# A change to a kernel

A Trainium2 kernel in raw Bass. Each change is traced through the code before it is run; then its result is given, and at the end why.

## The inputs

From the reference program:

~~~python
kernel_name = 'mk_seq_postln_d1_jaxref_r8_92af12'
~~~

The reference program's inputs, by name, type and shape:

~~~text
L0_attn_x: float32 [8, 1024, 128]
L0_attn_gamma: float32 [128]
L0_attn_beta: float32 [128]
L0_attn_f_in_w: float32 [512, 128]
L0_attn_f_conv_w: float32 [256, 1, 4]
L0_attn_f_conv_b: float32 [256]
L0_attn_f_xproj_w: float32 [40, 256]
L0_attn_f_dt_w: float32 [256, 8]
L0_attn_f_dt_b: float32 [256]
L0_attn_f_A_log: float32 [256, 16]
L0_attn_f_D: float32 [256]
L0_attn_f_out_w: float32 [128, 256]
L0_attn_b_in_w: float32 [512, 128]
L0_attn_b_conv_w: float32 [256, 1, 4]
L0_attn_b_conv_b: float32 [256]
L0_attn_b_xproj_w: float32 [40, 256]
L0_attn_b_dt_w: float32 [256, 8]
L0_attn_b_dt_b: float32 [256]
L0_attn_b_A_log: float32 [256, 16]
L0_attn_b_D: float32 [256]
L0_attn_b_out_w: float32 [128, 256]
L0_ffn_Wg: float32 [128, 8]
L0_ffn_bg: float32 [8]
L0_ffn_W0: float32 [8, 128, 512]
L0_ffn_b0: float32 [8, 512]
L0_ffn_W1: float32 [8, 128, 512]
L0_ffn_b1: float32 [8, 512]
L0_ffn_W2: float32 [8, 512, 128]
L0_ffn_b2: float32 [8, 128]
~~~

## The kernel

This version passes the check below. Parts that the changes do not touch are left out, as marked.

~~~python
from contextlib import ExitStack
import concourse.bass as bass
import numpy as np
from concourse import mybir
F32 = mybir.dt.float32
BF16 = mybir.dt.bfloat16
ALU = mybir.AluOpType
ACT = mybir.ActivationFunctionType
AX_X = mybir.AxisListType.X
EXP_LN_TABLES = "natural_log_exp_and_others"
B, L, D = 8, 1024, 128
P = 128
DI = 2 * D
NH = DI // P
N = 16
TAPS = 4
R = 8
CH = 512
NC = L // CH
BLK = L // P
CB = CH // P
NSEG = 2 * NC
STEPS = NSEG * N
# ... lines 24 to 31 stand in the diff
XR = 3 * BC + R
DIRS = ("f_", "b_")
C_SLOTS = 4
PREPARE = {0: ("u", 0), 1: ("u", 1), 8: ("xdbl", 0), 9: ("rest", 0),
           10: ("dt", 0), 11: ("dt", 1), 12: ("low", 0), 13: ("dtu", 0)}
Z_SLOTS = {6: 1, 23: 2, 38: 3, 53: 0}
FINISH = {1: ("gate", 0), 2: ("turn", 0), 3: ("turn", 1), 4: ("out", 0), 5: ("residual", 0)}
# ... lines 39 to 56 stand in the diff
    if local in FINISH:
        name, i = FINISH[local]
        tiles.append((name, (seg - 1) // NSEG, (seg - 1) % NSEG, i))
    if local in PREPARE:
        name, i = PREPARE[local]
        tiles.append((name, (seg + 1) // NSEG, (seg + 1) % NSEG, i))
        if name == "xdbl":
# ... lines 64 to 81 stand in the diff
        events.append(("z", 0 if s else 1, s, 0))
    if r == 0 and 0 <= u < UNITS:
        events.append(("gates", -1, u))
    if k in Z_SLOTS:
        s = Z_SLOTS[k]
        later.append(("z", 0 if s else 1, s, 1))
# ... lines 88 to 114 stand in the diff
    with ExitStack() as ctx:
        def sb(name, shape, dt=F32):
            return ctx.enter_context(nc.sbuf_tensor(name, shape, dt))
        def psum(name, shape, dt=F32):
            return ctx.enter_context(nc.psum_tensor(name, shape, dt))
        def sem(name):
            return ctx.enter_context(nc.semaphore(name))
        ident = sb("ident", [P, P])
        flip = sb("flip", [P, P])
        pick = sb("pick", [3 * BC, BC], BF16)
        prio = sb("prio", [P, E])
# ... lines 126 to 134 left out
        d_skip = sb("d_skip", [P, 2, NH])
        out_w = sb("out_w", [P, 2, NH, D])
        gamma = sb("gamma", [P, 1])
# ... lines 138 to 149 stand in the diff
        mean = sb("mean", [P, BLK])
        apart = sb("apart", [P, BLK])
        rstd = sb("rstd", [P, BLK])
        var = sb("var", [P, BLK])
        newton = sb("newton", [P, BLK])
        xnT = sb("xnT", [P, 2, TAPS - 1 + L])
        uc = sb("uc", [P, NH, CH])
        gate = sb("gate", [P, 2, CB, DI])
        parts = sb("parts", [3 * BC, 2, CH], BF16)
        rest = sb("rest", [P, CH])
# ... lines 160 to 163 left out
        du = sb("du", [P, NH, CH])
        decay = sb("decay", [P, 4, NH, CH])
        c_rep = sb("c_rep", [P, C_SLOTS, CH])
        drive = sb("drive", [P, 2, NH, CH])
        state = sb("state", [P, 4, NH, CH])
# ... lines 169 to 181 stand in the diff
        gap = sb("gap", [P, BLK])
        ratio = sb("ratio", [P, BLK])
# ... lines 184 to 198 stand in the diff
        stats_ready, var_ready, log_ready, root_ready = sem("stats_ready"), sem("var_ready"), sem("log_ready"), sem("root_ready")
        scratch_ready, scratch_free, chain = sem("scratch_ready"), sem("scratch_free"), sem("chain")
        xn_ready, taps_ready, uc_ready = sem("xn_ready"), sem("taps_ready"), sem("uc_ready")
        hi_ready, rest_ready, mid_ready, parts_ready = sem("hi_ready"), sem("rest_ready"), sem("mid_ready"), sem("parts_ready")
        exp_ready, soft_ready, dt_ready = sem("exp_ready"), sem("soft_ready"), sem("dt_ready")
        dtu_ready, du_ready = sem("dtu_ready"), sem("du_ready")
        b_ready, rows_stored = sem("b_ready"), sem("rows_stored")
        c_loaded = [sem(f"c_loaded_{i}") for i in range(C_SLOTS)]
        decay_ready, drive_ready, scan_ready = sem("decay_ready"), sem("drive_ready"), sem("scan_ready")
        summed_rows = sem("summed_rows")
# ... lines 209 to 218 stand in the diff
        def tile_wait(eng, b, tile):
            wait(eng, scratch_ready, tile_count(b, tile))
        def left_wait(eng, b, tile):
            wait(eng, scratch_free, tile_count(b, tile))
        def last_count(b, k):
            s, n = divmod(k, N)
            d, c = divmod(s, NC)
            return b * 2 * (NC - 1) * N + (d * (NC - 1) + c) * N + n + 1
# ... lines 227 to 232 left out
        for i, d in enumerate(DIRS):
# ... lines 234 to 243 left out
            ]
            for c in range(3):
                mamba_loads.append((xproj[:, i, :, c * BC:(c + 1) * BC],
# ... lines 247 to 257 stand in the diff
            sp.sem_inc(stored, 16)
            sp.dma_start(xn[:], x_rows[0]).then_inc(x_loaded, 16)
            for dst, src in mamba_loads:
                sp.dma_start(dst, src).then_inc(mamba_loaded, 16)
# ... lines 262 to 268 stand in the diff
                        s = arg[0]
                        sp.wait_ge(hi_ready, q * NSEG + s + 1)
                        if q * NSEG + s >= 2:
# ... lines 272 to 281 left out
                    elif name == "res_load" and b > 0:
                        sp.wait_ge(x1_ready, b)
                        sp.dma_start(res[:], x_rows[b]).then_inc(res_loaded, 16)
                    elif name == "xn_load":
                        tile_wait(sp, b, ("xnT", 1, 0, 2 * NC - 1))
# ... lines 287 to 295 stand in the diff
            claimed = []
            def claim(b):
                wait(pe, scratch_free, before(b, lambda i: len(tiles_of(i))) + len(claimed))
                claimed.append(b)
# ... lines 300 to 322 left out
            def scratch_tile(b, q, name, s, i):
# ... lines 324 to 364 left out
                elif name == "out":
                    claim(b)
                    for j in range(CB):
                        for h in range(NH):
                            mm = pe.matmul(scratch[:, j * D:(j + 1) * D], y_turn[:, h, j * P:(j + 1) * P],
                                           out_w[:, d, h, :], start=(h == 0), stop=(h == NH - 1))
                elif name == "x1T":
                    if i == 0:
# ... lines 373 to 420 stand in the diff
                    elif name == "sum":
                        sum_states(b, b + off, *arg)
# ... lines 423 to 434 stand in the diff
            iterations(iteration)
        @block.scalar
        def _(act):
# ... lines 438 to 448 left out
            def root(b, event):
                nth = before(b, lambda i: len(norms_of(i))) + norms_of(b).index(event)
                act.wait_ge(var_ready, nth + 1)
                act.activation(rstd[:], var[:], ACT.Ln).then_inc(log_ready, 1)
# ... lines 453 to 472 stand in the diff
                                   bias=beta[:], scale=gamma[:]).then_inc(scratch_free, 1)
                elif name == "u":
                    wait(act, dtu_ready, q * NSEG + s)
                    act.activation(uc[:, i, :], scratch[:], ACT.Identity,
                                   bias=conv_b[:, d, i:i + 1]).then_inc(scratch_free, 1)
# ... lines 478 to 489 left out
                elif name == "dt":
# ... lines 491 to 494 left out
                    if i == NH - 1:
                        left_wait(act, b, event)
                        act.activation(dt[:, s % 2], dt[:, s % 2], ACT.Exp, scale=-1.0).then_inc(exp_ready, 1)
                        act.wait_ge(exp_ready, q * NSEG + s + 1)
                        act.activation(dt[:, s % 2], dt[:, s % 2], ACT.Ln, bias=1.0).then_inc(soft_ready, 1)
# ... lines 500 to 506 stand in the diff
                    act.activation(x1T[:, i * CH:(i + 1) * CH], scratch[:], ACT.Copy).then_inc(scratch_free, 1)
# ... lines 508 to 517 stand in the diff
                for event in events_of(b):
                    name, off, *arg = event
                    if name == "decay":
                        decays(b + off, *arg)
                    elif name == "spread":
                        root(b, event)
                    elif name == "mid":
                        s = arg[0]
                        act.wait_ge(rest_ready, (b + off) * NSEG + s + 1)
                        act.activation(parts[BC:2 * BC, s % 2, :], rest[BC:2 * BC, :], ACT.Copy)
                        act.activation(mid[2 * BC:, :], rest[2 * BC:3 * BC, :], ACT.Copy).then_inc(mid_ready, 1)
                    elif name == "comb":
                        act.wait_ge(gap_ready, b + off + 1)
# ... lines 531 to 538 stand in the diff
            act.wait_ge(a_ready, 1)
            act.activation(a_neg[:], a_exp[:], ACT.Copy, scale=-1.0).then_inc(a_ready, 1)
            act.wait_ge(a_ready, 2)
# ... lines 542 to 570 stand in the diff
                if which == 0:
                    dve.wait_ge(x_loaded, 16 * (q + 1))
# ... lines 573 to 601 stand in the diff
                ins.then_inc(done, 1)
            def drive_step(q, k):
# ... lines 604 to 622 left out
            def times_u(q, s):
# ... lines 624 to 627 left out
                wait(dve, summed, q * STEPS + N * (s - 1) + 1)
                for h in range(NH):
                    ins = dve.tensor_scalar(du[:, h, :], uc[:, h, :], d_skip[:, s // NC, h:h + 1], None, ALU.mult)
# ... lines 631 to 686 stand in the diff
                    if name == "drive":
                        drive_step(q, *arg)
# ... lines 689 to 718 left out
                    elif name == "residual":
# ... lines 720 to 725 left out
                        dve.scalar_tensor_tensor(res[:, at:at + CB, :], res[:, at:at + CB, :], 1.0 if d else 2.0,
                                                 rest[:].rearrange("p (i e) -> p i e", i=CB), ALU.mult,
                                                 ALU.add).then_inc(summed_rows, 1)
                    elif name == "best":
# ... lines 730 to 744 stand in the diff
                dve.tensor_tensor(in_u[:, i], taps(i).rearrange("p e t -> p t e"),
                                  in_w[:, i:i + 1, 0:DI].to_broadcast([P, TAPS, DI]), ALU.mult).then_inc(taps_ready, 1)
# ... lines 747 to 769 left out
    rows = _np.arange(3 * BC)[:, None] % BC == _np.arange(BC)[None, :]
# ... lines 771 to 782 left out
~~~

## The check

Each version is built for the chip and then run in the instruction-level simulator with its race detector on. The run must end, and the outputs must be finite and agree with the reference within bounds. A version can fail by a data race, a semaphore race, a deadlock, NaN or inf, wrong values, a read of memory that it has not written, or a refusal by the build. The simulator fills memory that was never written with NaN and refuses most reads of bytes that still belong to an earlier tile. The race detector takes semaphore waits and drains, with what follows from them, as order. Queue order serves between TensorE's matmuls and transposes, except in the row-tile case below; on another engine it does not order a compute instruction's write after an earlier compute instruction's read, whatever the distance. It also counts as data races, when nothing orders them, two engines on one PSUM bank and 32-partition quadrant, reads included; two matmuls from different row tiles of one tiling mode into one bank and quadrant; and two Pool instructions in which different Q7 cores both read or both write the same 16 partitions, the cores being counted from each operand's start partition. A wait on an engine's compute instruction covers its earlier compute instructions. Most reads of SBUF or PSUM bytes last written under another tensor's name are refused, padding included.

## Change 1, to the kernel above

~~~diff
--- before.py
+++ after.py
@@ -24,8 +24,13 @@
 E = 8
 HID = 512
 HB = HID // P
-UNITS = NC * E
-SUBS = UNITS * HB
+TILES = 2 * BLK + E - 1
+UNITS = (TILES + 1) // 2
+SLOTS = TILES * P
+RING = 6
+TILE_DMAS = 5
+ROWS3 = 3 * HB
+BIAS = 3 * P
 EPS = 1e-5
 NEG = -3.0e38
 BC = 2 * N
@@ -39,18 +44,22 @@
 NEXT_NORM = {17: ("stats", 0), 18: ("spread", 0), 20: ("normal", 0), 29: ("xnT", 0), 30: ("xnT", 1),
              45: ("xnT", 2), 46: ("xnT", 3)}
 ROUTE = {6: ("stats", 1), 7: ("spread", 1), 8: ("normal", 1), 9: ("x1T", 0), 10: ("logits", 0), 11: ("best", 0),
-         12: ("comb", 0), 13: ("combT", 0), 14: ("b2", 0)}
-SECOND = ("x1T", "combT", "b2")
-OUT_NORM = {61: ("stats", 2), 62: ("spread", 2), 63: ("normal", 2)}
-FFN_FROM = 11
-SP_EVENTS = {2: ("store", -2), 12: ("res_load", 0), 52: ("xn_load", 2)}
+         12: ("comb", 0), 13: ("rank", 0)}
+SECOND = ("x1T",)
+OUT_NORM = {5: ("combine", 0), 9: ("stats", 2), 10: ("spread", 2), 12: ("normal", 2)}
+SCATTER = {15: 0, 16: 4, 17: 8, 18: 12}
+GATHER = {0: 0, 1: 4, 2: 8, 3: 12}
+FFN_FROM = 23
+SP_EVENTS = {14: ("store", -2), 12: ("res_load", 0), 52: ("xn_load", 2)}
 def slot_events(k):
     def at(step):
         return step // STEPS, step % STEPS
     seg, local = divmod(k, N)
     u, r = divmod(k - FFN_FROM, 3)
     events = [("c_load", *at(k + 3)), ("decay", *at(k + 2))]
-    hidden = [("hidden", -1, u * HB + j) for j in ((), (0, 1), (2, 3))[r] if 0 <= u < UNITS]
+    if k in GATHER:
+        events += [("gather", -2, GATHER[k] + j) for j in range(4)]
+    hidden = [("hidden", -1, 2 * u + j) for j in ((), (0,), (1,))[r] if 0 <= 2 * u + j < TILES]
     events += hidden
     events += [("drive", *at(k + 1)), ("scan", 0, k), ("sum", *at(k - 2))]
     tiles = []
@@ -64,18 +73,24 @@
             tiles.append(("rows_store", (seg + 1) // NSEG, (seg + 1) % NSEG, 0))
         if name == "dt" and i == 0:
             tiles.append(("mid", (seg + 1) // NSEG, (seg + 1) % NSEG, 0))
-    for table, off in ((NEXT_NORM, 1), (ROUTE, -1), (OUT_NORM, -1)):
+    for table, off in ((NEXT_NORM, 1), (ROUTE, -1), (OUT_NORM, -2)):
         if k in table:
             tiles.append((table[k][0], off, 0, table[k][1]))
     events += tiles
     if k in SP_EVENTS:
         events.append(SP_EVENTS[k])
-    for du, j in ((), ((-1, 2), (-1, 3)), ((0, 0), (0, 1)))[r]:
-        if 0 <= u + du < UNITS:
-            events.append(("down", -1, (u + du) * HB + j))
-    events += [("product",) + e[1:] for e in hidden]
-    if r == 1 and 0 <= u - 1 < UNITS:
-        events.append(("add", -1, u - 1))
+    if k in SCATTER:
+        events += [("scatter", -1, SCATTER[k] + j) for j in range(4)]
+    ahead, rest = divmod(k - FFN_FROM + 4, 3)
+    if rest == 0:
+        events += [("tile_load", -1, i) for i in (2 * ahead, 2 * ahead + 1) if 0 <= i < TILES]
+    if r == 0 and 0 <= u - 1 < UNITS:
+        events.append(("down", -1, u - 1))
+    if r == 1 and u == UNITS:
+        events.append(("y_last", -1))
+    if r == 2 and 0 <= u + 1 < UNITS:
+        events.append(("xT", -1, u + 1))
+    events += [("hg",) + e[1:] for e in hidden]
     later = [(e[0], e[1], e[2], 1) for e in tiles if e[0] in SECOND]
     if k in Z_SLOTS:
         s = Z_SLOTS[k]
@@ -88,27 +103,20 @@
     events.append(("b_row", *at(k + 2)))
     return events + later
 ITERATION = [e for k in range(STEPS) for e in slot_events(k)]
-SCRATCH_TILES = ("u", "z", "xdbl", "dt", "turn", "out", "xnT", "x1T", "logits", "combT", "b2")
-LINKS = {"spread": 2, "normal": 4, "stats": 0, "best": 12, "comb": 5}
+SCRATCH_TILES = ("u", "z", "xdbl", "dt", "turn", "out", "xnT", "x1T", "logits", "rank")
 def events_of(b):
-    return [e for e in ITERATION if not isinstance(b, int) or 0 <= b + e[1] < B]
+    return [e for e in ITERATION if 0 <= b + e[1] < B]
 def before(b, count):
-    if isinstance(b, int):
-        return sum(count(i) for i in range(-1, b))
-    return before(1, count) + (b - 1) * count(1)
+    return sum(count(i) for i in range(-1, b))
 def tiles_of(b):
     return [e for e in events_of(b) if e[0] in SCRATCH_TILES]
 def norms_of(b):
     return [e for e in events_of(b) if e[0] == "spread"]
 def iterations(do):
-    for b in range(-1, B + 1):
+    for b in range(-1, B + 2):
         do(b)
-FFN = [("g", HB * e[2] + j) if e[0] == "gates" else ("h", e[2]) for e in ITERATION
-       if e[0] in ("gates", "hidden") for j in range(HB if e[0] == "gates" else 1)]
-FFN_AT = {t: i for i, t in enumerate(FFN)}
-HG_SLOTS = 4
-FFN_BANKS = 3
-assert len(FFN) == 2 * SUBS
+def tiles_in(u):
+    return [i for i in (2 * u, 2 * u + 1) if i < TILES]
 def build(nc, a, out):
     x_rows = a["x"].rearrange("b (c p) d -> b p c d", p=P)
     out_rows = out.rearrange("b (c p) d -> b p c d", p=P)
@@ -138,12 +146,15 @@
         beta = sb("beta", [P, 1])
         wg = sb("wg", [P, E])
         bg = sb("bg", [P, E])
-        w0 = sb("w0", [P, E, HID])
-        w1 = sb("w1", [P, E, HID])
-        w2 = sb("w2", [P, E, HB, D])
-        b0 = sb("b0", [P, E, HB])
-        b1 = sb("b1", [P, E, HB])
-        b2 = sb("b2", [E, D])
+        b0 = sb("b0", [P, E * HB])
+        b1 = sb("b1", [P, E * HB])
+        ones = sb("ones", [P, P], BF16)
+        earlier = sb("earlier", [P, P], BF16)
+        which = sb("which", [ROWS3, HB * P], BF16)
+        steps = sb("steps", [P, BLK])
+        ones_f = sb("ones_f", [P, E])
+        tile_no = sb("tile_no", [P, TILES])
+        wide = sb("wide", [P, HB * P], BF16)
         xn = sb("xn", [P, BLK, D])
         res = sb("res", [P, BLK, D])
         stats = sb("stats", [P, BLK, 6])
@@ -169,13 +180,11 @@
         last = sb("last", [P, N, NH])
         one = sb("one", [P, NH])
         y_turn = du
-        x1 = sb("x1", [P, BLK, D])
-        x1T = sb("x1T", [P, L])
+        x1 = sb("x1", [P, 2, BLK, D])
         logits = sb("logits", [P, BLK, E])
         work = sb("work", [P, BLK, E])
         first = sb("first", [P, BLK, E])
         second = sb("second", [P, BLK, E])
-        comb = sb("comb", [P, BLK, E])
         m1 = sb("m1", [P, BLK])
         m2 = sb("m2", [P, BLK])
         vmax = sb("vmax", [P, BLK])
@@ -184,15 +193,40 @@
         wsum = sb("wsum", [P, BLK])
         weight1 = sb("weight1", [P, BLK])
         weight2 = sb("weight2", [P, BLK])
-        combT = uc[0:E].rearrange("e h t -> e (h t)")
-        g_act = sb("g_act", [P, 2, HB, CH])
-        hg = sb("hg", [P, HG_SLOTS, CH])
+        chosen = sb("chosen", [P, BLK, E], BF16)
+        over = sb("over", [P, E, BLK])
+        ntiles = sb("ntiles", [P, E])
+        ends = sb("ends", [P, E])
+        begins = sb("begins", [P, E])
+        passed = sb("passed", [P, TILES, E])
+        expert_f = sb("expert_f", [P, TILES])
+        expert = sb("expert", [P, TILES], mybir.dt.int32)
+        place = sb("place", [P, BLK, E])
+        slots_f = sb("slots_f", [P, 2, BLK])
+        slots = sb("slots", [P, 2 * BLK], mybir.dt.uint32)
+        w0 = sb("w0", [P, RING, HID])
+        w1 = sb("w1", [P, RING, HID])
+        w2 = sb("w2", [P, RING, HB, D])
+        bias = sb("bias", [ROWS3, RING, BIAS], BF16)
+        raw = sb("raw", [E * HB, BIAS])
+        cut = sb("cut", [E * HB, 3, BIAS], BF16)
+        xs = sb("xs", [P, RING, D])
+        xsT = sb("xsT", [P, 2, 2, P])
+        g_act = sb("g_act", [P, 2, HB * P])
+        hg = sb("hg", [P, 2, HB * P])
+        ys = sb("ys", [P, 2, 2, D])
+        y_back = sb("y_back", [P, 2 * BLK, D])
+        x1T = y_back[:, 0:BLK, :].rearrange("p i d -> p (i d)")
         b_rep = psum("b_rep", [P, CH])
         scratch = psum("scratch", [P, CH])
         y_acc = psum("y_acc", [P, CB, DI])
-        ffn_in = psum("ffn_in", [P, FFN_BANKS, CH])
-        ffn_out = psum("ffn_out", [P, CB, D])
+        ffn_g = psum("ffn_g", [P, 2, HB * P])
+        ffn_h = psum("ffn_h", [P, HB * P])
+        ffn_out = psum("ffn_out", [P, 4, P])
         bc_rows = nc.dram_tensor("bc_rows", [2, BC, CH], F32).ap()
+        x_sorted = nc.dram_tensor("x_sorted", [SLOTS, D], F32).ap()
+        y_sorted = nc.dram_tensor("y_sorted", [SLOTS, D], F32).ap()
+        bias_rows = nc.dram_tensor("bias_rows", [E, ROWS3, BIAS], BF16).ap()
         mamba_loaded, ffn_loaded = sem("mamba_loaded"), sem("ffn_loaded")
         x_loaded, res_loaded, rows_ready, stored = (sem(n) for n in ("x_loaded", "res_loaded", "rows_ready", "stored"))
         a_ready, one_ready, pad_ready = sem("a_ready"), sem("one_ready"), sem("pad_ready")
@@ -209,10 +243,18 @@
         last_ready, ch_ready, summed, gated = sem("last_ready"), sem("ch_ready"), sem("summed"), sem("gated")
         x1_ready, gap_ready, ratio_ready, comb_ready = (
             sem(n) for n in ("x1_ready", "gap_ready", "ratio_ready", "comb_ready"))
-        tile_ready, g_ready, hg_ready, hg_used, unit_added = (
-            sem(n) for n in ("tile_ready", "g_ready", "hg_ready", "hg_used", "unit_added"))
+        chosen_ready, slots_ready, scattered, gathered, combined = (
+            sem(n) for n in ("chosen_ready", "slots_ready", "scattered", "gathered", "combined"))
+        tile_loaded = [sem(f"tile_loaded_{i}") for i in range(RING)]
+        y_stored = [sem(f"y_stored_{i}") for i in range(2)]
+        xT_ready, xT_copied, gate_ready, g_ready, h_ready, hg_ready, down_ready, y_ready = (
+            sem(n) for n in ("xT_ready", "xT_copied", "gate_ready", "g_ready", "h_ready", "hg_ready", "down_ready",
+                             "y_ready"))
+        raw_loaded, raw_ready, raw_copied, cut_ready, rest_cut, half_ready, low_cut, bias_stored, zeroed = (
+            sem(n) for n in ("raw_loaded", "raw_ready", "raw_copied", "cut_ready", "rest_cut", "half_ready", "low_cut", "bias_stored", "zeroed"))
+        consts_ready = sem("consts_ready")
         def wait(eng, s, value):
-            if not (isinstance(value, int) and value <= 0):
+            if value > 0:
                 eng.wait_ge(s, value)
         def tile_count(b, tile):
             return before(b, lambda i: len(tiles_of(i))) + tiles_of(b).index(tile) + 1
@@ -247,11 +289,13 @@
                                     a[d + "xproj_w"][:, R:R + BC].rearrange("(h p) r -> p h r", p=P)))
         ffn_loads = [
             (wg[:], a["Wg"]), (bg[:], a["bg"].rearrange("(o e) -> o e", o=1).to_broadcast([P, E])),
-            (w0[:], a["W0"].rearrange("e d h -> d e h")), (w1[:], a["W1"].rearrange("e d h -> d e h")),
-            (w2[:], a["W2"].rearrange("e (j p) d -> p e j d", p=P)),
-            (b0[:], a["b0"]), (b1[:], a["b1"]),
-            (b2[:], a["b2"]),
         ]
+        raw_loads = [
+            (b1[:], a["b1"].rearrange("p e j -> p (e j)")), (b0[:], a["b0"].rearrange("p e j -> p (e j)")),
+            (raw[:].rearrange("(e j) c -> e j c", j=HB)[:, 0, 2 * P:], a["b2"]),
+        ]
+        def tile_index(q, i):
+            return q * TILES + i
         block = ctx.enter_context(nc.Block())
         @block.sync
         def _(sp):
@@ -262,7 +306,33 @@
             sp.dma_start(res[:], x_rows[0]).then_inc(res_loaded, 16)
             for dst, src in ffn_loads:
                 sp.dma_start(dst, src).then_inc(ffn_loaded, 16)
-            for b in range(-1, B + 1):
+            sp.wait_ge(consts_ready, 2)
+            for dst, src in raw_loads:
+                sp.dma_start(dst, src).then_inc(raw_loaded, 16)
+            sp.dma_start(x_sorted.rearrange("(i p) d -> p i d", p=P),
+                         y_back[:, 0:1, :].to_broadcast([P, TILES, D])).then_inc(zeroed, 16)
+            def tile_load(q, i):
+                at = tile_index(q, i)
+                slot = at % RING
+                if i == 0:
+                    sp.wait_ge(scattered, 16 * 2 * BLK * (q + 1))
+                    sp.wait_ge(slots_ready, q + 1)
+                    if q == 0:
+                        sp.wait_ge(bias_stored, 16 * 3)
+                if at >= RING:
+                    sp.wait_ge(down_ready, at - RING + 1)
+                e = sp.value_load(expert[0:1, i:i + 1], min_val=0, max_val=E - 1)
+                sp.dma_start(xs[:, slot, :], x_sorted[i * P:(i + 1) * P, :]).then_inc(tile_loaded[slot], 16)
+                sp.dma_start(w1[:, slot, :], a["W1"][bass.ds(e, 1), :, :].rearrange("o d h -> d (o h)")).then_inc(tile_loaded[slot], 16)
+                sp.dma_start(bias[:, slot, :], bias_rows[bass.ds(e, 1), :, :].rearrange("o r c -> r (o c)")).then_inc(tile_loaded[slot], 16)
+                sp.dma_start(w0[:, slot, :], a["W0"][bass.ds(e, 1), :, :].rearrange("o d h -> d (o h)")).then_inc(tile_loaded[slot], 16)
+                sp.dma_start(w2[:, slot], a["W2"][bass.ds(e, 1), :, :].rearrange("o (j p) d -> p (o j) d", p=P)).then_inc(tile_loaded[slot], 16)
+            def y_store(q, u):
+                n = len(tiles_in(u))
+                sp.wait_ge(y_ready, q * UNITS + u + 1)
+                sp.dma_start(y_sorted[2 * u * P:(2 * u + n) * P, :].rearrange("(i p) d -> p i d", p=P),
+                             ys[:, u % 2, 0:n]).then_inc(y_stored[u % 2], 16)
+            for b in range(-1, B + 2):
                 for name, off, *arg in events_of(b):
                     q = b + off
                     if name == "rows_store":
@@ -287,9 +357,18 @@
                         sp.dma_start(xn[:], x_rows[b + 2]).then_inc(x_loaded, 16)
                     elif name == "store":
                         sp.wait_ge(rows_ready, q + 1)
-                        sp.dma_start(out_rows[q], x1[:]).then_inc(stored, 16)
-            sp.wait_ge(rows_ready, B)
-            sp.dma_start(out_rows[B - 1], x1[:]).then_inc(stored, 16)
+                        sp.dma_start(out_rows[q], x1[:, q % 2]).then_inc(stored, 16)
+                    elif name == "tile_load":
+                        tile_load(q, *arg)
+                    elif name == "hidden" and arg[0] % 2 == 0 and arg[0]:
+                        y_store(q, arg[0] // 2 - 1)
+                    elif name == "y_last":
+                        y_store(q, UNITS - 1)
+                if b == 0:
+                    sp.wait_ge(low_cut, 1)
+                    for g in range(3):
+                        sp.dma_start(bias_rows.rearrange("e (j g) c -> g (e j) c", g=3)[g],
+                                     cut[:, g, :]).then_inc(bias_stored, 16)
             sp.wait_ge(stored, 16 * (B + 1))
         @block.tensor
         def _(pe):
@@ -373,48 +452,67 @@
                         pe.wait_ge(x1_ready, q + 1)
                     claim(b)
                     for j in range(CB):
-                        mm = pe.transpose(scratch[:, j * P:(j + 1) * P], x1[:, i * CB + j, :], ident[:])
+                        mm = pe.transpose(scratch[:, j * P:(j + 1) * P], x1[:, q % 2, i * CB + j, :], ident[:])
                 elif name == "logits":
                     claim(b)
                     for j in range(BLK):
                         mm = pe.matmul(scratch[:, j * E:(j + 1) * E], x1T[:, j * P:(j + 1) * P], wg[:],
                                        start=True, stop=True)
-                elif name == "combT":
-                    if i == 0:
-                        pe.wait_ge(comb_ready, q + 1)
+                elif name == "rank":
+                    pe.wait_ge(chosen_ready, q + 1)
                     claim(b)
-                    for j in range(CB):
-                        mm = pe.matmul(scratch[0:E, j * P:(j + 1) * P], comb[:, i * CB + j, :], ident[:],
-                                       start=True, stop=True)
-                elif name == "b2":
-                    claim(b)
-                    for j in range(CB):
-                        r = i * CB + j
-                        mm = pe.matmul(scratch[:, j * D:(j + 1) * D], combT[:, r * P:(r + 1) * P], b2[:],
-                                       start=True, stop=True)
+                    pe.matmul(scratch[:, 0:BLK * E], earlier[:], chosen[:].rearrange("p i e -> p (i e)"),
+                              start=True, stop=False, skip_group_check=True)
+                    for j in range(BLK):
+                        mm = pe.matmul(scratch[:, (j + 1) * E:(BLK + 1) * E], ones[:],
+                                       chosen[:, j:j + 1, :].to_broadcast([P, BLK - j, E]), start=False,
+                                       stop=(j == BLK - 1), skip_group_check=True)
                 mm.then_inc(scratch_ready, 1)
-            def ffn_tile(q, kind, sub):
-                at = FFN_AT[(kind, sub)]
-                if at >= FFN_BANKS:
-                    old = FFN[at - FFN_BANKS]
-                    pe.wait_ge(g_ready if old[0] == "g" else hg_ready, q * SUBS + old[1] + 1)
-                u, j = divmod(sub, HB)
-                c, e = divmod(u, E)
-                pe.matmul(ffn_in[:, at % FFN_BANKS, :], (w1 if kind == "g" else w0)[:, e, j * P:(j + 1) * P],
-                          x1T[:, c * CH:(c + 1) * CH], start=True, stop=True).then_inc(tile_ready, 1)
-            def down(q, sub):
-                u, j = divmod(sub, HB)
-                pe.wait_ge(hg_ready, q * SUBS + sub + 1)
-                if j == 0 and u:
-                    wait(pe, unit_added, q * UNITS + u)
-                for i in range(CB):
-                    mm = pe.matmul(ffn_out[:, i, :], hg[:, sub % HG_SLOTS, i * P:(i + 1) * P], w2[:, u % E, j, :],
-                                   start=(j == 0 and i == 0), stop=(j == HB - 1), skip_group_check=True)
-                mm.then_inc(hg_used, 1)
+            def sorted_T(q, u):
+                if u or q:
+                    pe.wait_ge(y_ready, q * UNITS + u - 1)
+                for i in tiles_in(u):
+                    at = tile_index(q, i)
+                    pe.wait_ge(tile_loaded[at % RING], 16 * TILE_DMAS * (at // RING + 1))
+                    mm = pe.transpose(ffn_out[:, i % 2, :], xs[:, at % RING, :], ident[:])
+                mm.then_inc(xT_ready, 1)
+            def hidden_tile(q, i, bank, w, part):
+                slot = tile_index(q, i) % RING
+                pe.matmul(bank, bias[:, slot, part * P:(part + 1) * P], which[:], start=True, stop=False,
+                          skip_group_check=True)
+                for j in range(HB):
+                    mm = pe.matmul(bank[:, j * P:(j + 1) * P], w[:, slot, j * P:(j + 1) * P],
+                                   xsT[:, i // 2 % 2, i % 2, :], start=False, stop=(j == HB - 1),
+                                   skip_group_check=True)
+                return mm
+            def gates(q, u):
+                pe.wait_ge(xT_copied, q * UNITS + u + 1)
+                for i in tiles_in(u):
+                    wait(pe, g_ready, tile_index(q, i) - 1)
+                    hidden_tile(q, i, ffn_g[:, i % 2, :], w1, 0).then_inc(gate_ready, 1)
+            def hidden(q, i):
+                wait(pe, hg_ready, tile_index(q, i))
+                hidden_tile(q, i, ffn_h[:], w0, 1).then_inc(h_ready, 1)
+            def down(q, u):
+                wait(pe, y_ready, q * UNITS + u)
+                for i in tiles_in(u):
+                    slot = tile_index(q, i) % RING
+                    pe.wait_ge(hg_ready, tile_index(q, i) + 1)
+                    pe.matmul(ffn_out[:, 2 + i % 2, :], wide[0:ROWS3, 0:P], bias[:, slot, 2 * P:], start=True, stop=False,
+                              skip_group_check=True)
+                    for j in range(HB):
+                        mm = pe.matmul(ffn_out[:, 2 + i % 2, :], hg[:, i % 2, j * P:(j + 1) * P], w2[:, slot, j, :],
+                                       start=False, stop=(j == HB - 1), skip_group_check=True)
+                    mm.then_inc(down_ready, 1)
             def iteration(b):
                 claimed.clear()
+                if b == 0:
+                    pe.wait_ge(raw_loaded, 16 * len(raw_loads))
+                    pe.transpose(ffn_h[0:E * HB, 0:P], b1[:], ident[:])
+                    pe.transpose(ffn_h[0:E * HB, P:2 * P], b0[:], ident[:]).then_inc(raw_ready, 1)
                 if b == 1:
                     pe.wait_ge(ffn_loaded, 16 * len(ffn_loads))
+                    pe.wait_ge(consts_ready, 3)
                 for name, off, *arg in events_of(b):
                     if name == "b_row":
                         b_row(b + off, *arg)
@@ -423,12 +521,13 @@
                     elif name in SCRATCH_TILES:
                         scratch_tile(b, b + off, name, *arg)
                     elif name == "gates":
-                        for j in range(HB):
-                            ffn_tile(b + off, "g", arg[0] * HB + j)
+                        gates(b + off, *arg)
                     elif name == "hidden":
-                        ffn_tile(b + off, "h", *arg)
+                        hidden(b + off, *arg)
                     elif name == "down":
                         down(b + off, *arg)
+                    elif name == "xT":
+                        sorted_T(b + off, *arg)
             pe.wait_ge(mamba_loaded, 16 * len(mamba_loads))
             pe.wait_ge(taps_ready, 2)
             pe.wait_ge(pad_ready, 1)
@@ -453,20 +552,28 @@
                 act.wait_ge(log_ready, nth + 1)
                 act.activation(rstd[:], rstd[:], ACT.Exp, scale=-0.5).then_inc(root_ready, 1)
             def gates(q, u):
-                if u >= 2:
-                    wait(act, hg_ready, q * SUBS + (u - 1) * HB)
-                for j in range(HB):
-                    at = FFN_AT[("g", u * HB + j)]
-                    act.wait_ge(tile_ready, q * 2 * SUBS + at + 1)
-                    act.activation(g_act[:, u % 2, j, :], ffn_in[:, at % FFN_BANKS, :], ACT.Silu,
-                                   bias=b1[:, u % E, j:j + 1]).then_inc(g_ready, 1)
+                for i in tiles_in(u):
+                    at = tile_index(q, i)
+                    wait(act, hg_ready, at - 1)
+                    act.wait_ge(gate_ready, at + 1)
+                    act.activation(g_act[:, i % 2, :], ffn_g[:, i % 2, :], ACT.Silu).then_inc(g_ready, 1)
                 if FFN_FROM + 3 * u not in Z_SLOTS:
                     exp_ln_tables()
+            def sorted_T(q, u):
+                n = len(tiles_in(u))
+                act.wait_ge(xT_ready, q * UNITS + u + 1)
+                act.activation(xsT[:, u % 2, 0:n], ffn_out[:, 0:n, :], ACT.Copy).then_inc(xT_copied, 1)
+            def down(q, u):
+                n = len(tiles_in(u))
+                act.wait_ge(down_ready, tile_index(q, tiles_in(u)[-1]) + 1)
+                wait(act, y_stored[u % 2], 16 * (q * (UNITS // 2) + u // 2))
+                act.activation(ys[:, u % 2, 0:n], ffn_out[:, 2:2 + n, :], ACT.Copy).then_inc(y_ready, 1)
             def scratch_tile(b, q, event):
                 name, off, s, i = event
                 d, c = divmod(s, NC)
-                if name != "b2":
-                    tile_wait(act, b, event)
+                if name == "rank":
+                    return
+                tile_wait(act, b, event)
                 if name == "xnT":
                     t0 = TAPS - 1 + (i % NC) * CH
                     act.activation(xnT[:, i // NC, t0:t0 + CH], scratch[:], ACT.Identity,
@@ -500,7 +607,7 @@
                 elif name == "turn":
                     act.activation(y_turn[:, i, :], scratch[:], ACT.Copy).then_inc(scratch_free, 1)
                 elif name == "out":
-                    if not isinstance(b, int) or b < B:
+                    if b < B:
                         act.wait_ge(rows_stored, 16 * (q * NSEG + s + 2))
                     act.activation(rest[:], scratch[:], ACT.Copy).then_inc(scratch_free, 1)
                 elif name == "x1T":
@@ -508,10 +615,13 @@
                 elif name == "logits":
                     act.activation(logits[:], scratch[:, 0:BLK * E].rearrange("p (i e) -> p i e", i=BLK),
                                    ACT.Copy).then_inc(scratch_free, 1)
-                elif name == "combT":
-                    if not isinstance(b, int) or b < B:
-                        wait(act, dtu_ready, b * NSEG + 2)
-                    act.activation(combT[:, i * CH:(i + 1) * CH], scratch[0:E, :], ACT.Copy).then_inc(scratch_free, 1)
+            def bias_parts():
+                act.wait_ge(raw_ready, 1)
+                act.activation(raw[:, 0:2 * P], ffn_h[0:E * HB, 0:2 * P], ACT.Copy).then_inc(raw_copied, 1)
+                act.wait_ge(raw_copied, 1)
+                act.activation(cut[:, 0, :], raw[:], ACT.Copy).then_inc(cut_ready, 1)
+                act.wait_ge(rest_cut, 1)
+                act.activation(cut[:, 1, :], raw[:], ACT.Copy).then_inc(half_ready, 1)
             def iteration(b):
                 if b == 1:
                     act.wait_ge(ffn_loaded, 16 * len(ffn_loads))
@@ -531,8 +641,14 @@
                         act.activation(ratio[:], gap[:], ACT.Exp).then_inc(ratio_ready, 1)
                     elif name == "gates":
                         gates(b + off, *arg)
+                    elif name == "xT":
+                        sorted_T(b + off, *arg)
+                    elif name == "down":
+                        down(b + off, *arg)
                     elif name in SCRATCH_TILES:
                         scratch_tile(b, b + off, event)
+                if b == 0:
+                    bias_parts()
             act.wait_ge(mamba_loaded, 16 * len(mamba_loads))
             exp_ln_tables()
             act.activation(a_exp[:], a_log[:], ACT.Exp).then_inc(a_ready, 1)
@@ -542,29 +658,60 @@
             iterations(iteration)
         @block.gpsimd
         def _(pool):
+            def times_c(b, k):
+                s, n = divmod(k, N)
+                pool.wait_ge(scan_ready, b * STEPS + k + 1)
+                pool.wait_ge(c_loaded[k % C_SLOTS], 16 * (STEPS // C_SLOTS * b + k // C_SLOTS + 1))
+                if s % NC < NC - 1:
+                    pool.tensor_tensor(last[:, n, :], state[:, k % 4, :, CH - 1], one[:],
+                                       ALU.mult).then_inc(last_ready, 1)
+                    pool.wait_ge(last_ready, last_count(b, k))
+                pool.tensor_tensor(state[:, k % 4], state[:, k % 4],
+                                   c_rep[:, k % 4:k % 4 + 1, :].to_broadcast([P, NH, CH]),
+                                   ALU.mult).then_inc(ch_ready, 1)
+            def scatter(q, j):
+                if j == 0:
+                    pool.wait_ge(slots_ready, q + 1)
+                    pool.wait_ge(zeroed, 16)
+                pool.indirect_dma_start(x_sorted, bass.IndirectOffsetOnAxis(ap=slots[:, j:j + 1], axis=0),
+                                        x1[:, q % 2, j % BLK, :], None).then_inc(scattered, 16)
+            def gather(q, j):
+                if j == 0:
+                    for i in range(2):
+                        pool.wait_ge(y_stored[i], 16 * (UNITS // 2) * (q + 1))
+                pool.indirect_dma_start(y_back[:, j, :], None, y_sorted,
+                                        bass.IndirectOffsetOnAxis(ap=slots[:, j:j + 1], axis=0)).then_inc(gathered, 16)
+            def iteration(b):
+                for name, off, *arg in events_of(b):
+                    if name == "scan":
+                        times_c(b + off, *arg)
+                    elif name == "scatter":
+                        scatter(b + off, *arg)
+                    elif name == "gather":
+                        gather(b + off, *arg)
             pool.memset(one[:], 1.0).then_inc(one_ready, 1)
-            pool.wait_ge(one_ready, 1)
-            for b in range(B):
-                for k in range(STEPS):
-                    s, n = divmod(k, N)
-                    pool.wait_ge(scan_ready, b * STEPS + k + 1)
-                    pool.wait_ge(c_loaded[k % C_SLOTS], 16 * (STEPS // C_SLOTS * b + k // C_SLOTS + 1))
-                    if s % NC < NC - 1:
-                        pool.tensor_tensor(last[:, n, :], state[:, k % 4, :, CH - 1], one[:],
-                                           ALU.mult).then_inc(last_ready, 1)
-                        pool.wait_ge(last_ready, last_count(b, k))
-                    pool.tensor_tensor(state[:, k % 4], state[:, k % 4],
-                                       c_rep[:, k % 4:k % 4 + 1, :].to_broadcast([P, NH, CH]),
-                                       ALU.mult).then_inc(ch_ready, 1)
+            pool.memset(raw[:], 0.0).then_inc(consts_ready, 1)
+            pool.memset(y_back[:, 0, :], 0.0).then_inc(consts_ready, 1)
+            pool.memset(ones_f[:], 1.0).then_inc(one_ready, 1)
+            pool.memset(ones[:], 1.0).then_inc(one_ready, 1)
+            pool.memset(wide[:], 1.0).then_inc(one_ready, 1)
+            pool.iota(steps[:], [[P, BLK]], base=0, channel_multiplier=0, allow_small_or_imprecise_dtypes=True)
+            pool.iota(tile_no[:], [[1, TILES]], base=0, channel_multiplier=0, allow_small_or_imprecise_dtypes=True)
+            pool.wait_ge(one_ready, 4)
+            pool.affine_select(earlier[:], ones[:], [[1, P]], ALU.is_gt, 0.0, base=0, channel_multiplier=-1)
+            pool.affine_select(which[:], wide[0:ROWS3, :], [[-3, HB], [0, P]], ALU.is_ge, 0.0, base=0,
+                               channel_multiplier=1).then_inc(one_ready, 1)
+            pool.wait_ge(one_ready, 5)
+            pool.affine_select(which[:], which[:], [[3, HB], [0, P]], ALU.is_ge, 0.0, base=2,
+                               channel_multiplier=-1).then_inc(consts_ready, 1)
+            iterations(iteration)
         @block.vector
         def _(dve):
             linked = [0]
-            def links(b):
-                return sum(LINKS.get(e[0], 0) for e in events_of(b))
-            def link(b, ins):
+            def link(ins):
                 linked[0] += 1
                 ins.then_inc(chain, 1)
-                dve.wait_ge(chain, before(b, links) + linked[0])
+                dve.wait_ge(chain, linked[0])
             def spread_over(v):
                 return v[:].rearrange("p (i o) -> p i o", o=1).to_broadcast([P, BLK, E])
             def stats_of(b, q, which):
@@ -573,29 +720,31 @@
                 elif which == 1:
                     dve.wait_ge(summed_rows, (q + 1) * NSEG)
                 else:
-                    dve.wait_ge(unit_added, (q + 1) * UNITS)
+                    dve.wait_ge(combined, q + 1)
+                src = (xn[:], res[:], x1[:, q % 2])[which]
                 for i in range(BLK):
-                    ins = dve.bn_stats(stats[:, i, :], (xn, res, x1)[which][:, i, :])
+                    ins = dve.bn_stats(stats[:, i, :], src[:, i, :])
                 ins.then_inc(stats_ready, 1)
             def spread(b, event):
                 nth = before(b, lambda i: len(norms_of(i))) + norms_of(b).index(event)
                 dve.wait_ge(stats_ready, nth + 1)
                 dve.tensor_tensor(mean[:], stats[:, :, 1], stats[:, :, 4], ALU.add)
                 dve.tensor_tensor(apart[:], stats[:, :, 1], stats[:, :, 4], ALU.subtract)
-                link(b, dve.tensor_tensor(var[:], stats[:, :, 2], stats[:, :, 5], ALU.add))
+                link(dve.tensor_tensor(var[:], stats[:, :, 2], stats[:, :, 5], ALU.add))
                 dve.tensor_scalar(mean[:], mean[:], 0.5, None, ALU.mult)
                 dve.tensor_scalar(var[:], var[:], 1.0 / D, EPS, ALU.mult, ALU.add)
-                link(b, dve.scalar_tensor_tensor(apart[:], apart[:], 0.25, apart[:], ALU.mult, ALU.mult))
+                link(dve.scalar_tensor_tensor(apart[:], apart[:], 0.25, apart[:], ALU.mult, ALU.mult))
                 dve.tensor_tensor(var[:], var[:], apart[:], ALU.add).then_inc(var_ready, 1)
             def normal(b, q, which, nth):
                 dve.wait_ge(root_ready, nth + 1)
-                link(b, dve.tensor_tensor(newton[:], var[:], rstd[:], ALU.mult))
-                link(b, dve.tensor_tensor(newton[:], newton[:], rstd[:], ALU.mult))
-                link(b, dve.tensor_scalar(newton[:], newton[:], -0.5, 1.5, ALU.mult, ALU.add))
-                link(b, dve.tensor_tensor(rstd[:], rstd[:], newton[:], ALU.mult))
-                src, dst, done = ((xn, xn, xn_ready), (res, x1, x1_ready), (x1, x1, rows_ready))[which]
-                if which == 1:
-                    dve.wait_ge(stored, 16 * (q + 1))
+                link(dve.tensor_tensor(newton[:], var[:], rstd[:], ALU.mult))
+                link(dve.tensor_tensor(newton[:], newton[:], rstd[:], ALU.mult))
+                link(dve.tensor_scalar(newton[:], newton[:], -0.5, 1.5, ALU.mult, ALU.add))
+                link(dve.tensor_tensor(rstd[:], rstd[:], newton[:], ALU.mult))
+                x1q = x1[:, q % 2]
+                src, dst, done = ((xn[:], xn[:], xn_ready), (res[:], x1q, x1_ready), (x1q, x1q, rows_ready))[which]
+                if which == 1 and q > 1:
+                    dve.wait_ge(stored, 16 * q)
                 for i in range(BLK):
                     ins = dve.tensor_scalar(dst[:, i, :], src[:, i, :], mean[:, i:i + 1], rstd[:, i:i + 1],
                                             ALU.subtract, ALU.mult)
@@ -631,56 +780,72 @@
                 ins.then_inc(du_ready, 1)
                 dve.wait_ge(dt_ready, q * NSEG + s + 1)
                 dve.tensor_tensor(dtu[:, s % 2], dt[:, s % 2], uc[:], ALU.mult).then_inc(dtu_ready, 1)
-            def hidden(q, sub):
-                u, j = divmod(sub, HB)
-                at = FFN_AT[("h", sub)]
-                dve.wait_ge(tile_ready, q * 2 * SUBS + at + 1)
-                dve.wait_ge(g_ready, q * SUBS + sub + 1)
-                if sub >= HG_SLOTS:
-                    wait(dve, hg_used, q * SUBS + sub + 1 - HG_SLOTS)
-                dve.scalar_tensor_tensor(hg[:, sub % HG_SLOTS, :], ffn_in[:, at % FFN_BANKS, :], b0[:, u % E, j:j + 1],
-                                         g_act[:, u % 2, j, :], ALU.add, ALU.mult).then_inc(hg_ready, 1)
-            def add_unit(b, q, u):
-                c, e = divmod(u, E)
-                dve.wait_ge(hg_used, q * SUBS + HB * (u + 1))
-                if u:
-                    wait(dve, unit_added, q * UNITS + u)
-                else:
-                    left_wait(dve, b, ("b2", -1, 0, 1))
-                for i in range(CB):
-                    r = c * CB + i
-                    ins = dve.scalar_tensor_tensor(x1[:, r, :], ffn_out[:, i, :], comb[:, r, e:e + 1], x1[:, r, :],
-                                                   ALU.mult, ALU.add)
-                ins.then_inc(unit_added, 1)
+            def hidden(q, i):
+                at = tile_index(q, i)
+                dve.wait_ge(h_ready, at + 1)
+                dve.wait_ge(g_ready, at + 1)
+                wait(dve, down_ready, at - 1)
+                dve.tensor_tensor(hg[:, i % 2, :], ffn_h[:], g_act[:, i % 2, :], ALU.mult).then_inc(hg_ready, 1)
+            def combine(q):
+                dve.wait_ge(gathered, 16 * 2 * BLK * (q + 1))
+                for c, w in enumerate((weight1, weight2)):
+                    for i in range(BLK):
+                        ins = dve.scalar_tensor_tensor(x1[:, q % 2, i, :], y_back[:, c * BLK + i, :], w[:, i:i + 1],
+                                                       x1[:, q % 2, i, :], ALU.mult, ALU.add)
+                    if c == 0:
+                        link(ins)
+                ins.then_inc(combined, 1)
+            def slots_of(b, q, event):
+                tile_wait(dve, b, event)
+                link(dve.tensor_tensor(over[:], scratch[:, BLK * E:(BLK + 1) * E].rearrange("p (e o) -> p e o", o=1)
+                                       .to_broadcast([P, E, BLK]), steps[:].rearrange("p (o i) -> p o i", o=1)
+                                       .to_broadcast([P, E, BLK]), ALU.is_gt))
+                link(dve.tensor_reduce(ntiles[:], over[:], AX_X, ALU.add))
+                link(dve.tensor_tensor_scan(ends[:], ones_f[:], ntiles[:], 0.0, ALU.mult, ALU.add))
+                link(dve.tensor_tensor(begins[:], ends[:], ntiles[:], ALU.subtract))
+                dve.scalar_tensor_tensor(place[:], begins[:].rearrange("p (o e) -> p o e", o=1).to_broadcast([P, BLK, E]),
+                                         float(P), scratch[:, 0:BLK * E].rearrange("p (i e) -> p i e", i=BLK),
+                                         ALU.mult, ALU.add).then_inc(scratch_free, 1)
+                link(dve.tensor_tensor(passed[:], tile_no[:].rearrange("p (i o) -> p i o", o=1).to_broadcast([P, TILES, E]),
+                                       ends[:].rearrange("p (o e) -> p o e", o=1).to_broadcast([P, TILES, E]), ALU.is_ge))
+                link(dve.tensor_reduce(expert_f[:], passed[:], AX_X, ALU.add))
+                dve.tensor_scalar(expert[:], expert_f[:], float(E - 1), None, ALU.min)
+                left_wait(dve, b, event)
+                dve.tensor_tensor(first[:], first[:], place[:], ALU.mult)
+                link(dve.tensor_tensor(second[:], second[:], place[:], ALU.mult))
+                dve.tensor_reduce(slots_f[:, 0, :], first[:], AX_X, ALU.add)
+                link(dve.tensor_reduce(slots_f[:, 1, :], second[:], AX_X, ALU.add))
+                dve.tensor_copy(slots[:], slots_f[:].rearrange("p c i -> p (c i)")).then_inc(slots_ready, 1)
             def first_best(b, of, best, mask):
-                link(b, dve.tensor_reduce(best[:], of[:], AX_X, ALU.max))
-                link(b, dve.tensor_tensor(mask[:], of[:], spread_over(best), ALU.is_equal))
-                link(b, dve.tensor_tensor(mask[:], mask[:], prio[:].rearrange("p (o e) -> p o e", o=1)
+                link(dve.tensor_reduce(best[:], of[:], AX_X, ALU.max))
+                link(dve.tensor_tensor(mask[:], of[:], spread_over(best), ALU.is_equal))
+                link(dve.tensor_tensor(mask[:], mask[:], prio[:].rearrange("p (o e) -> p o e", o=1)
                                           .to_broadcast([P, BLK, E]), ALU.mult))
-                link(b, dve.tensor_reduce(vmax[:], mask[:], AX_X, ALU.max))
-                link(b, dve.tensor_tensor(mask[:], mask[:], spread_over(vmax), ALU.is_equal))
+                link(dve.tensor_reduce(vmax[:], mask[:], AX_X, ALU.max))
+                link(dve.tensor_tensor(mask[:], mask[:], spread_over(vmax), ALU.is_equal))
             def best_two(b):
                 left_wait(dve, b, ("logits", -1, 0, 0))
-                link(b, dve.tensor_tensor(logits[:], logits[:], bg[:].rearrange("p (o e) -> p o e", o=1)
+                link(dve.tensor_tensor(logits[:], logits[:], bg[:].rearrange("p (o e) -> p o e", o=1)
                                           .to_broadcast([P, BLK, E]), ALU.add))
                 first_best(b, logits, m1, first)
-                link(b, dve.scalar_tensor_tensor(work[:], first[:], NEG, logits[:], ALU.mult, ALU.add))
+                link(dve.scalar_tensor_tensor(work[:], first[:], NEG, logits[:], ALU.mult, ALU.add))
                 first_best(b, work, m2, second)
                 dve.tensor_tensor(gap[:], m2[:], m1[:], ALU.subtract).then_inc(gap_ready, 1)
+                dve.tensor_tensor(chosen[:], first[:], second[:], ALU.add).then_inc(chosen_ready, 1)
             def shares(b, q):
                 dve.wait_ge(ratio_ready, q + 1)
-                link(b, dve.tensor_scalar(wsum[:], ratio[:], 1.0, None, ALU.add))
-                link(b, dve.reciprocal(weight1[:], wsum[:]))
-                link(b, dve.tensor_tensor(weight2[:], weight1[:], ratio[:], ALU.mult))
-                link(b, dve.tensor_tensor(first[:], first[:], spread_over(weight1), ALU.mult))
-                link(b, dve.tensor_tensor(second[:], second[:], spread_over(weight2), ALU.mult))
-                dve.tensor_tensor(comb[:], first[:], second[:], ALU.add).then_inc(comb_ready, 1)
-            def scratch_rows(i):
-                return scratch[:].rearrange("p (i e) -> p i e", i=i)
+                link(dve.tensor_scalar(wsum[:], ratio[:], 1.0, None, ALU.add))
+                link(dve.reciprocal(weight1[:], wsum[:]))
+                link(dve.tensor_tensor(weight2[:], weight1[:], ratio[:], ALU.mult))
+            def bias_parts():
+                dve.wait_ge(cut_ready, 1)
+                dve.tensor_tensor(raw[:], raw[:], cut[:, 0, :], ALU.subtract).then_inc(rest_cut, 1)
+                dve.wait_ge(half_ready, 1)
+                dve.tensor_tensor(cut[:, 2, :], raw[:], cut[:, 1, :], ALU.subtract).then_inc(low_cut, 1)
             def iteration(b):
-                linked[0] = 0
                 if b == 1:
                     dve.wait_ge(ffn_loaded, 16 * len(ffn_loads))
+                    dve.wait_ge(consts_ready, 3)
                 for event in events_of(b):
                     name, off, *arg = event
                     q = b + off
@@ -730,15 +895,14 @@
                         best_two(b)
                     elif name == "comb":
                         shares(b, q)
-                    elif name == "b2":
-                        tile_wait(dve, b, event)
-                        rows = x1[:, arg[1] * CB:(arg[1] + 1) * CB, :]
-                        dve.tensor_tensor(rows, scratch_rows(CB), rows, ALU.add).then_inc(scratch_free, 1)
-                    elif name == "product":
+                    elif name == "rank":
+                        slots_of(b, q, event)
+                    elif name == "hg":
                         hidden(q, *arg)
-                    elif name == "add":
-                        add_unit(b, q, *arg)
-                assert not isinstance(b, int) or linked[0] == links(b), (linked, links(b))
+                    elif name == "combine":
+                        combine(q)
+                if b == 0:
+                    bias_parts()
             dve.memset(xnT[:, :, 0:TAPS - 1], 0.0).then_inc(pad_ready, 1)
             dve.wait_ge(mamba_loaded, 16 * len(mamba_loads))
             for i in range(2):
~~~

### Trace

1. Hunks in order.
- Constants: `TILES` = 2*8+8-1 = 23, `UNITS` = 12, `RING` = 6, `ROWS3` = 12.
- Schedule: `FFN_FROM` becomes 23. `rank`, `combine`, `scatter`, `gather`, `tile_load`, `xT`, `hg` and `y_last` are new; `down` becomes per unit.
- Counting helpers lose the symbolic case; iterations run from -1 to B+1.
- SBUF: expert weights become rings; `x1` is doubled; `x1T` becomes a view of `y_back`. PSUM: `ffn_g`, `ffn_h`, `ffn_out`. DRAM: `x_sorted`, `y_sorted`, `bias_rows`. New semaphores.
- SP: bias loads, zero fill of `x_sorted`, `tile_load`, `y_store`.
- PE: `rank`, `sorted_T`, `gates`, `hidden`, `down`.
- ACT: Silu per tile, `xsT` and `ys` copies, `bias_parts`.
- Pool: constants, scatter, gather.
- DVE: `slots_of`, `combine`, `hidden`, `bias_parts`, and a running `link`.

2. Space. PSUM banks: `b_rep` 1, `scratch` 1, `y_acc` 4*256*4 = 4 KiB or 2, `ffn_g` 2, `ffn_h` 1, `ffn_out` 4*128*4 = 2 KiB or 1. The sum is 8 of 8. In SBUF the three weight tensors fall from 48 to 36 KiB per partition, `g_act` from 16 to 4 and `hg` from 8 to 4, while `x1` grows by 4 and `y_back` adds 8 with the 4 KiB `x1T` folded in. Smaller tiles do not reverse that.

3. Weight ring. Does `tile_load` overwrite a slot in use? For tile 6 of q=0, `at` = 6, slot 0, and the wait is `down_ready` >= 1, which is tile 0's final matmul. For tile 22 the wait is 17, so tile 16 is done. Unit a loads at slot 19+3a, while `down(a-3)` stands at 17+3a, earlier. PE expects 16*5*(at//6+1), and five DMAs increment the slot's semaphore. The last load is ordered by `down`, so two generations never share a semaphore in flight. This closes.

4. Scatter and gather. `slots` is rewritten at slot 13 of iteration q+2; the gathers using the old values sit at slots 0 to 3, and `combine` at slot 5 waits `gathered` >= 256*(q+1) on the same DVE. The gathers wait each `y_stored[i]` >= 96*(q+1); 12 units give six stores per parity. Scatter q+1 waits `slots_ready`, which DVE raises after its `hg` for tile 22 of q, and that follows PE's wait on the last tile load. Closed.

5. Rank matmuls. The first writes `scratch[:, 0:72]` from `earlier` with columns 0:64 only; `scratch[:, 0:BLK*E]` is 64 wide, matching. For j=0 the output is 8:72, 64 columns; for j=7 it is 64:72. Columns 64:72 have their bits cleared by the first `start=True`, so they begin by overwriting. The Trainium skill's PSUM page says exactly that of a clear bit. The counts up to 1024 are sums of 0/1 in fp32. Closed.

6. `y_back` as zero source. Pool memsets `y_back[:, 0, :]`; SP waits `consts_ready` >= 2 and issues the zero fill of `x_sorted` reading `y_back[:, 0:1, :]`, incrementing `zeroed`. Who writes those bytes next? ACT's `x1T` copy, at slot 9 of b=1: `x1T = y_back[:, 0:BLK, :]`, half 0 covering blocks 0 to 3. Does ACT wait for `zeroed`? The only printed wait is in Pool's `scatter`, `pool.wait_ge(zeroed, 16)`, at slot 15 of b=1, after slot 9. ACT's copy waits only for the scratch tile, which comes from PE after `x1_ready` from DVE. SP never waits for `zeroed` either, and its later DMAs on the same queue give no completion order: the DMA page says completion is not FIFO per issuing engine. In time the fill ends long before b=1, yet no semaphore records it. A DMA read and an ACT write of block 0 are left unordered.

7. The shared bank `ffn_out`. Transposes write columns 0:256 and `down` writes 256:512, in one bank on all four quadrants. ACT reads both halves. The order inside a slot is taken from `slot_events`: `down` is appended before `hg`, then `z`, then `gates`. For u=1, `xT(1)` is at slot 25 (u=0, r=2), `down(0)` and `gates(1)` at slot 26, `down` first.
- Forward direction: `sorted_T(1)` waits `y_ready` >= 0; no `down` is outstanding. `sorted_T(2)` at slot 28 waits `y_ready` >= 1, so ACT's read of unit 0's result is over. Closed.
- Reverse direction: ACT's `xsT` copy for unit 1 reads `ffn_out[:, 0:2]` and increments `xT_copied`. PE waits for it in `gates(1)`, but that stands behind `down(0)` on PE. Question: does `down(0)` have another wait that covers it?

8. Waits of `down(0)`: `y_ready` >= 0 is none; `hg_ready` >= 1 and 2 come from DVE, whose `hidden` waits `g_ready` from ACT's Silu at slot 23, before the copy at slot 25. A middle trip: `down(4)` at slot 38 waits `y_ready` >= 4, raised by ACT at slot 35, and `hg_ready` for tiles 8 and 9, resting on Silu at slot 35; the copy `xT(5)` is at slot 37. The last: `down(10)` at 56 against `xT(11)` at 55, same shape.

9. Could intervening PE work close it? Take u=3: copy at slot 31, `down(2)` at slot 32. PE's `sum` at 32 is of step 30, fed by a scan whose decay ACT issued at slot 28. Scratch claims at slot 32 wait for frees of earlier tiles, which ACT issued at or before slot 31's tiles, ahead of the copy. The unprinted body of `b_row` is not needed as a finding, since its inputs are prepared segments earlier or by DVE. Thus no printed wait puts the copy before the `down` matmul. The skill's PSUM page counts a PE write and an ACT read on one bank and quadrant as a collision even at disjoint columns.

10. Other places. The Pool-made constants that PE and DVE read are all covered by `consts_ready` >= 3 at b=1. In `bias_parts`, ACT's part follows `raw_ready`, DVE's follows `cut_ready`, and `rest_cut`, `half_ready` and `low_cut` chain the rest; the `bias_rows` stores wait `low_cut`. `x1[:, q%2]` is rewritten after `stored` >= 16*q, which with the initial 16 means store q-2 has landed.

11. Weighing. Steps 6 and 7–9 each show an unordered pair; the bank pair recurs every unit, the first at slots 25–26 of b=1, and the `y_back` pair arises at slot 9. Neither needs wrong values to appear. No deadlock or build fault was found to precede them. The forecast is a data race, with the `ffn_out` bank or the `y_back` reuse as its subject.

Verdict before the run: it fails with a data race (chance of passing: 11 in 100).

### Result

The version was refused by the build.

~~~text
AssertionError: Cannot rearrange SBTensorHandle or PSumTensorHandle across different partitions
  line 944, in kernel: build(nc, args, out)
  line 295, in build: (raw[:].rearrange("(e j) c -> e j c", j=HB)[:, 0, 2 * P:], a["b2"]),
~~~

## Trying a fix

The build stops at its line 295, the third entry of `raw_loads`. There `raw[:].rearrange("(e j) c -> e j c", j=HB)` splits the first dimension of `raw`, which is an SBUF tensor of `E * HB` = 32 partitions. The message says that an SBUF or PSUM tensor cannot be rearranged across partitions. The line is new in change 1; it is meant to put row e of `b2` on partition 4e, columns 256:384. A repair has to reach these eight separate partitions without splitting dimension 0. One plain one-partition slice per expert does that, and the rest of `raw` keeps its zeros. The splits `"e (j g) c -> g (e j) c"` and `"o (j p) d -> p (o j) d"` are on DRAM tensors, and the other printed SBUF rearranges keep `p` whole, so the same slip stands nowhere else in print.

~~~diff
--- before.py
+++ after.py
@@ -293,6 +293,5 @@
         raw_loads = [
             (b1[:], a["b1"].rearrange("p e j -> p (e j)")), (b0[:], a["b0"].rearrange("p e j -> p (e j)")),
-            (raw[:].rearrange("(e j) c -> e j c", j=HB)[:, 0, 2 * P:], a["b2"]),
-        ]
+        ] + [(raw[e * HB:e * HB + 1, 2 * P:], a["b2"][e:e + 1, :]) for e in range(E)]
         def tile_index(q, i):
             return q * TILES + i
~~~

Each new load names one partition of `raw` and one row of `b2`, so no partition dimension is split. PE waits for `16 * len(raw_loads)`, which grows from 48 to 160 with the list, and SP still issues the loads after both memsets. The main risk is what the refusal hid: steps 7 to 9 leave `down(u)` unordered against ACT's `xsT` copy of unit u+1 in `ffn_out`. A data race there is more likely than a pass. Chance of passing: 9 in 100.

The patched version failed with a data race.

~~~text
PsumBankConflict: PSUM bank conflict (core 0): Activation READ(ffn_out) and the earlier PE WRITE(ffn_out) both use PSUM bank 7, partitions 0-31, and nothing orders them: the earlier instruction is PE instruction #1131 and engine Activation is only synchronized with PE instructions through #1116. Two engines may not access one 2048-byte PSUM bank within the same 32-partition quadrant at the same time, reads included and whether or not their bytes overlap (here partitions 0-127 on PE and 0-127 on Activation): the bank is one single-ported RAM per partition and the hardware does not arbitrate. On trn2 the NEFF runs to completion and NRT reports TRAINIUM_NC_ERROR_TYPE_PSUM_COLLISION (NRT_EXEC_COMPLETED_WITH_ERR, code 1004), a colliding read can return corrupted data and a colliding Activation or DVE write is mostly dropped; measured for every pairing of a PE write, an Activation read or write and a DVE read or write in one block, clean across quadrants and across banks. Order the two with a semaphore wait, or put them on different banks. (neuron-cc's scheduler fences such pairs, in a pas
~~~

### A second try, on top of the first

The first fault is gone: the build now passes, and a race that the refusal hid shows. The message is cut at its end. Its pair is an Activation READ of `ffn_out` and PE instruction #1131, a WRITE of the same bank 7, while Activation is synchronized with PE only through #1116. Steps 7 to 9 of the trace found this pair. `sorted_T(u + 1)` transposes into columns 0:256 and raises `xT_ready`; ACT then reads them into `xsT`. PE's next ffn work is `down(u)`, which writes columns 256:512 of that bank. Its waits on `y_ready` and `hg_ready` cover only earlier ACT work, and `xT_copied` is first awaited in `gates(u + 1)`, behind it. `down(u)` must await that copy itself, u + 2 copies within the sequence, or all `UNITS` for the last unit. Another bank is not free.

~~~diff
--- before.py
+++ after.py
@@ -495,4 +495,5 @@
             def down(q, u):
                 wait(pe, y_ready, q * UNITS + u)
+                wait(pe, xT_copied, q * UNITS + min(u + 2, UNITS))
                 for i in tiles_in(u):
                     slot = tile_index(q, i) % RING
~~~

ACT's copy of unit u+1 needs only the transposes that PE issued before `down(u)`, so the new wait can end, and it orders the bank's read before the write. For unit 11 the count is 12(q+1), already reached. The opposite direction holds through `y_ready`. The zero fill's read of `y_back` in step 6 is likely ordered, since later loads on the same rings write after it and are awaited. Some risk of a further hidden fault remains. Chance of passing: 68 in 100.

The patched version passed the check.

The two runs confirm that the slices pass the build and that the added wait ends the bank conflict; the patched version was not run on a chip. The patch cures both. The overlap of `down(u)` with ACT's `xsT` copy, which it ends, was the fault itself; issuing `down(u)` behind `gates(u + 1)` was another place. "The opposite direction holds through `y_ready`" is false for unit 0 of q >= 1: the count there is 12q - 1, and later scratch claims order it.

## Why change 1 failed

The builder refuses a split of the partition axis of an `SBTensorHandle` or `PSumTensorHandle`, here `raw`, before any index is applied. Before the change `b2` was a tensor of `E` rows, loaded whole, so no view was needed. The Trainium skill's SBUF page says the like of compute operands: partitions come from dim 0, which steps one row.

The second rule is that two engines on one PSUM bank and quadrant need a wait between them, whichever columns they use. Before the change `ffn_out` held only the results of `down`, and `hg_used` and `unit_added` ordered PE and DVE on it in both directions; for unit 0 of a later sequence, where `down` did not wait for `unit_added`, PE's wait for `x1_ready` did.

On a chip. The build refuses this version, so no program exists and nothing reaches a chip.

The trace in hindsight. No step tested the operands of `raw_loads`. Step 1 lists "bias loads", and step 10 covers only the later chain in `bias_parts`. Step 11 found no build fault and so forecast a data race.

Steps 7 to 9 hold: their race was hidden by the refusal and came out in the next run. Step 7 closed the forward direction after checking only units 1 and 2 of q = 0. For unit 0 of q >= 1 the `y_ready` wait is one short of the previous sequence's last unit. The order is there all the same: between the two, PE claims scratch tiles and so waits for frees that ACT issues after its `ys` copy.

Step 6 calls its pair unordered, which is wrong, and step 11 repeats it. Within one ring a later packet's write comes after an earlier packet's read. SP issues later `xn` loads behind the zero fill, both DMAs span 128 partitions and so use the same sixteen rings, and DVE waits for `x_loaded` before it raises the `x1_ready` on which the `x1T` copy rests. The patched version keeps both accesses as they were and passed. Step 5 misstates the first rank matmul as writing `scratch[:, 0:72]`; it writes 0:64, as the same step says next.

To carry over. When a change adds a view of an SBUF or PSUM tensor, compare each `rearrange` with the declared shape and check that the first axis, the partitions, is left whole. Do this for DMA operands as well, before tracing any ordering. A refusal by the build can hide a race, so keep the ordering faults already found.
